# A change to a kernel

A Trainium2 kernel in raw Bass. Each change is traced through the code before it is run; then its result is given, and at the end why.

## The inputs

From the reference program:

~~~python
kernel_name = 'mk_gnn_ffn_d4_gnn_r16_d9afd5'
~~~

The reference program's inputs, by name, type and shape:

~~~text
x: float32 [625, 512]
src: int32 [20000]
dst: int32 [20000]
edge_type_32: int32 [20000]
edge_weight: float32 [20000]
edge_weight1: float32 [20000, 1]
L0_gnn_weight: float32 [8, 512, 512]
L0_gnn_bias: float32 [512]
L0_ffn_Wg: float32 [512, 16]
L0_ffn_bg: float32 [16]
L0_ffn_We: float32 [16, 512, 512]
L0_ffn_be: float32 [16, 512]
L1_gnn_W_conv: float32 [512, 128]
L1_gnn_b_conv: float32 [128]
L1_gnn_W_lin: float32 [128, 512]
L1_gnn_b_lin: float32 [512]
L1_ffn_gate_weight: float32 [1, 512, 8]
L1_ffn_experts: float32 [8, 512, 512]
L2_gnn_bases: float32 [8, 512, 512]
L2_gnn_w_comp: float32 [32, 8]
L2_gnn_h_bias: float32 [512]
L2_ffn_W_ih: float32 [4, 2048, 512]
L2_ffn_W_hh: float32 [4, 2048, 512]
L2_ffn_b_ih: float32 [4, 2048]
L2_ffn_b_hh: float32 [4, 2048]
L2_ffn_W_sel: float32 [4, 1536]
L2_ffn_b_sel: float32 [4]
L3_gnn_W1: float32 [512, 1024]
L3_gnn_att_src1: float32 [4, 256]
L3_gnn_att_dst1: float32 [4, 256]
L3_gnn_b1: float32 [1024]
L3_gnn_W2: float32 [1024, 1024]
L3_gnn_att_src2: float32 [4, 256]
L3_gnn_att_dst2: float32 [4, 256]
L3_gnn_b2: float32 [1024]
L3_gnn_fcW: float32 [1024, 512]
L3_gnn_fcb: float32 [512]
L3_ffn_r_w1: float32 [512, 128]
L3_ffn_r_b1: float32 [128]
L3_ffn_r_w2: float32 [128, 3]
L3_ffn_r_b2: float32 [3]
L3_ffn_wq0: float32 [512, 512]
L3_ffn_wk0: float32 [512, 512]
L3_ffn_wv0: float32 [512, 512]
L3_ffn_wo0: float32 [512, 512]
L3_ffn_wq1: float32 [512, 512]
L3_ffn_wk1: float32 [512, 256]
L3_ffn_wv1: float32 [512, 256]
L3_ffn_wo1: float32 [512, 512]
L3_ffn_wq2: float32 [512, 512]
L3_ffn_wk2: float32 [512, 64]
L3_ffn_wv2: float32 [512, 64]
L3_ffn_wo2: float32 [512, 512]
~~~

## The kernel

This version passes the check below. Parts that the changes do not touch are left out, as marked.

~~~python
from contextlib import ExitStack
import concourse.bass as bass
from concourse import mybir
from concourse.alu_op_type import AluOpType as ALU
F32 = mybir.dt.float32
F16 = mybir.dt.float16
BF16 = mybir.dt.bfloat16
U32 = mybir.dt.uint32
I32 = mybir.dt.int32
ACT = mybir.ActivationFunctionType
X_AXIS = mybir.AxisListType.X
RMAX = bass.bass_isa.ReduceOp.absmax
N = 625
D = 512
R = 125
NT = N // R
KC = D // 128
E = 20000
# ... lines 19 to 25 stand in the diff
def allocate(nc, ctx, I):
    B = Buffers()
    B.I = I
    def sb(name, shape, dt):
        return ctx.enter_context(nc.sbuf_tensor(name, shape, dt))
    def sem(name):
        return ctx.enter_context(nc.semaphore(name))
    B.x = sb("x", [R, NT, D], F32)
    B.xn_full = sb("xn", [128, NT * D], F32)
    B.xn = B.xn_full[0:R, :].rearrange("p (j d) -> p j d", j=NT)
    B.xnT = sb("xnT", [128, KC * N], F32)
    B.ident = sb("ident", [128, 128], F32)
    B.iota_h = sb("iota_h", [R, N], F16)
    B.iota_f = sb("iota_f", [R, N], F32)
    B.ones = sb("ones", [128, 128], F32)
    B.zero = sb("zero", [128, 512], BF16)
    B.srci = sb("srci", [R, ET], I32)
    B.w = sb("w", [R, ET], F32)
    B.srcf = sb("srcf", [R, ET], F32)
    B.dstf = sb("dstf", [R, ET], F32)
    B.cnt = sb("cnt", [R, NT, N], F32)
    B.wdeg = sb("wdeg", [R, NT], F32)
    B.stats = sb("ln_stats_sb", [R, NT, 6], F32)
    B.mv = sb("ln_mv", [R, NT, 2], F32)
    B.var = sb("ln_var_sb", [R, NT], F32)
    B.root = sb("ln_root", [R, NT], F32)
    B.rstd = sb("ln_rstd_sb", [R, NT], F32)
    B.bank = [ctx.enter_context(nc.psum_tensor(f"bank{i}", [128, 512], F32)) for i in range(8)]
    B.ln_stats, B.ln_aggr, B.ln_rstd, B.ln_norm, B.ln_turn, B.ln_xnT, B.ln_var, B.ln_sqrt = [
        sem(n) for n in ("ln_stats", "ln_aggr", "ln_rstd", "ln_norm", "ln_turn", "ln_xnT", "ln_var", "ln_sqrt")]
    B.ln_calls = 0
    return B
def load_constants(nc, B):
    I = B.I
    with ExitStack() as ctx:
        loaded = ctx.enter_context(nc.semaphore("const_loaded"))
# ... lines 62 to 123 left out
def count_edges(nc, ctx, B):
    I = B.I
    def sb(name, shape, dt):
        return here.enter_context(nc.sbuf_tensor(name, shape, dt))
    def sem(name):
        return nc.alloc_semaphore(name)
    (loaded, cast, wsplit, hot_ready, hot_used, wcols, done) = [
        sem("cnt_" + n) for n in "loaded cast wsplit hot_ready hot_used wcols done".split()]
    evac = sem("cnt_evac")
    S = N + 3
    TAIL = S - 512
    with ExitStack() as here:
# ... lines 136 to 180 left out
        def _(pe):
            for i in range(7):
                nc.tensor.matmul(B.bank[i][0:R, :], B.zero[0:R, 0:R], B.zero[0:R, :], start=True, stop=False)
            def add(k, b):
# ... lines 185 to 196 left out
def chebyshev(nc, ctx, B):
    I = B.I
    K = I["L0_gnn_weight"].shape[0]
    def sb(name, shape, dt):
        return here.enter_context(nc.sbuf_tensor(name, shape, dt))
    def sem(name):
        return nc.alloc_semaphore(name)
# ... lines 204 to 207 left out
    w_loaded = (w_loaded0, w_loaded1)
    xnT = B.xnT[:].rearrange("p (c n) -> p c n", c=KC)
    with ExitStack() as here:
        wk = sb("cheb_w", [128, 2, KC, D], F32)
        bias = sb("cheb_bias", [1, D], F32)
# ... lines 213 to 323 left out
def route_expert(nc, ctx, B):
    I = B.I
    EX = I["L0_ffn_Wg"].shape[1]
    def sb(name, shape, dt):
        return here.enter_context(nc.sbuf_tensor(name, shape, dt))
    def sem(name):
        return nc.alloc_semaphore(name)
# ... lines 331 to 334 left out
    xnT = B.xnT[:].rearrange("p (c n) -> p c n", c=KC)
    with ExitStack() as here:
# ... lines 337 to 345 left out
        score = sb("route_score", [1, EX], F32)
        total_e = sb("route_total_e", [1, 1], F32)
        inv = sb("route_inv", [1, 1], F32)
        best = sb("route_best", [1, 8], F32)
        pick = sb("route_pick", [1, 8], U32)
        gate = sb("route_gate", [1, 1], F32)
        gates = sb("route_gates", [R, 1], F32)
# ... lines 353 to 411 left out
SLOTS = 16
LOT = 4
AHEAD = 2
def gcn(nc, ctx, B):
    I = B.I
    H = I["L1_gnn_W_conv"].shape[1]
    def sb(name, shape, dt):
        return here.enter_context(nc.sbuf_tensor(name, shape, dt))
    def sem(name):
        return nc.alloc_semaphore(name)
    (loaded, deg_step, root_done, rsqrt_step, h_done, h_scaled, h_stored, idx_kept, hot_ready,
     hot_used, agg_done, agg_kept, bias_ready, bias_done, out_done) = [sem("gcn_" + n) for n in (
         "loaded deg_step root_done rsqrt_step h_done h_scaled h_stored idx_kept hot_ready "
         "hot_used agg_done agg_kept bias_ready bias_done out_done").split()]
# ... lines 426 to 428 left out
    xnT = B.xnT[:].rearrange("p (c n) -> p c n", c=KC)
    with ExitStack() as here:
# ... lines 431 to 442 left out
        rows = sb("gcn_rows", [R, SLOTS, H], F32)
# ... lines 444 to 467 left out
        def _(dve):
# ... lines 469 to 489 left out
            with dve.Fori(0, ET // SLOTS) as g:
                for i in range(SLOTS):
                    k = g * SLOTS + i
                    dve.wait_ge(hot_used, k + 1)
                    if i % LOT == 0:
                        at = (i + AHEAD * LOT) % SLOTS
# ... lines 496 to 550 left out
def choose_experts(nc, ctx, B):
    I = B.I
    EX = I["L1_ffn_experts"].shape[0]
    ROUNDS = -(-(N // EX) // 8)
    SPARE = 8 * ROUNDS - N // EX
    def sb(name, shape, dt):
        return here.enter_context(nc.sbuf_tensor(name, shape, dt))
    def sem(name):
        return nc.alloc_semaphore(name)
# ... lines 560 to 563 left out
    w_loaded = (w_loaded0, w_loaded1)
    xnT = B.xnT[:].rearrange("p (c n) -> p c n", c=KC)
    with ExitStack() as here:
        wg = sb("choose_wg", [128, KC, EX], F32)
        we = sb("choose_we", [128, 2, KC, D], F32)
        gates = sb("choose_gates", [R, NT, EX], F32)
# ... lines 570 to 577 left out
        order = sb("choose_order", [R, NT, EX], F32)
# ... lines 579 to 687 left out
def relational(nc, ctx, B):
    with nc.sbuf_tensor("rel_largest", [128, L2_BASES + 2], F32) as largest:
        B.largest = largest
        relational_rows(nc, ctx, B)
        relational_sum(nc, ctx, B)
def relational_rows(nc, ctx, B):
    I = B.I
# ... lines 695 to 699 left out
    def sb(name, shape, dt):
        return here.enter_context(nc.sbuf_tensor(name, shape, dt))
    def sem(name):
        return nc.alloc_semaphore(name)
# ... lines 704 to 707 left out
    w_loaded = (w_loaded0, w_loaded1)
# ... lines 709 to 711 left out
    B.rel_h = nc.dram_tensor("rel_h", (N * NR, D), F32, kind="Internal").ap()
    xnT = B.xnT[:].rearrange("p (c n) -> p c n", c=KC)
# ... lines 714 to 834 left out
BUFS = 4
def relational_sum(nc, ctx, B):
    I = B.I
    NR = I["c_w_compT"].shape[1]
    NB = L2_BASES
    def sb(name, shape, dt):
        return here.enter_context(nc.sbuf_tensor(name, shape, dt))
    def sem(name):
        return nc.alloc_semaphore(name)
    (loaded, idx_step, max_step, max_all, scale_step, norm_ready, hi_ready, lo_ready, hot_ready, used, bias_done,
     done) = [sem("sum_" + n) for n in (
         "loaded idx_step max_step max_all scale_step norm_ready hi_ready lo_ready hot_ready used bias_done "
         "done").split()]
    gathered = [sem(f"sum_gathered{i}") for i in range(SLOTS)]
    idx_ready = [sem(f"sum_idx_ready{i}") for i in range(SLOTS // LOT)]
    with ExitStack() as here:
        et = sb("sum_et", [R, ET], I32)
        norm = sb("sum_norm", [R, ET], F32)
        bias = sb("sum_bias", [1, D], F32)
# ... lines 854 to 856 left out
        rows = sb("sum_rows", [R, SLOTS, D], F32)
        parts = sb("sum_parts", [R, BUFS, 2, D], F16)
# ... lines 859 to 865 left out
        scale, inv = bits[0:R, 0:1].bitcast(F32), bits[0:R, 1:2].bitcast(F32)
# ... lines 867 to 886 left out
        def _(dve):
# ... lines 888 to 923 left out
            with dve.Fori(0, ET // SLOTS) as g:
                for i in range(SLOTS):
                    k = dve.snap(g * SLOTS + i)
                    dve.wait_ge(used, k + 1)
                    if i % LOT == 0:
                        at = (i + AHEAD * LOT) % SLOTS
                        nc.vector.tensor_copy(idx[:, at:at + LOT], idx_all[:, bass.ds(k + AHEAD * LOT, LOT)]
                                              ).then_inc(idx_ready[at // LOT], 1)
                    nc.vector.tensor_scalar(hot[:, i % BUFS, :], B.iota_h[:], B.dstf[:, bass.ds(k, 1)], None,
                                            ALU.is_equal).then_inc(hot_ready, 1)
                    dve.wait_ge(hi_ready, k + 1)
                    nc.vector.scalar_tensor_tensor(out=parts[:, i % BUFS, 1, :], in0=rows[:, i, :],
                                                   scalar=norm[:, bass.ds(k, 1)], in1=parts[:, i % BUFS, 0, :],
                                                   op0=ALU.mult, op1=ALU.subtract).then_inc(lo_ready, 1)
            dve.wait_ge(bias_done, 1)
            for m in range(NT):
                nc.vector.tensor_tensor(B.x[:, m, :], B.x[:, m, :], B.bank[NT][0:R, :], ALU.add
                                        ).then_inc(scale_step, 1)
            for m in range(NT):
                dve.wait_ge(scale_step, 8 + m)
                dve.wait_ge(done, m + 1)
                nc.vector.scalar_tensor_tensor(out=B.x[:, m, :], in0=B.bank[m][0:R, :], scalar=inv, in1=B.x[:, m, :],
                                               op0=ALU.mult, op1=ALU.add)
        @block.scalar
        def _(act):
            act.wait_ge(norm_ready, 1)
            with act.Fori(0, ET // SLOTS) as g:
                for i in range(SLOTS):
# ... lines 952 to 957 left out
                    nc.scalar.activation(parts[:, i % BUFS, 0, :], rows[:, i, :], ACT.Copy,
                                         scale=norm[:, bass.ds(k, 1)]).then_inc(hi_ready, 1)
        @block.tensor
        def _(pe):
            pe.wait_ge(loaded, 48)
            nc.tensor.matmul(B.bank[NT][0:R, :], B.ones[0:1, 0:R], bias[:], start=True, stop=True
# ... lines 964 to 967 left out
            with pe.Fori(0, ET // SLOTS) as g:
                for i in range(SLOTS):
                    pe.wait_ge(lo_ready, g * SLOTS + i + 1)
                    pe.wait_ge(hot_ready, g * SLOTS + i + 1)
                    for m in range(NT):
                        for a in range(2):
                            last = nc.tensor.matmul(B.bank[m][0:R, :], hot[:, i % BUFS, m * R:(m + 1) * R],
                                                    parts[:, i % BUFS, a, :], start=False, stop=False)
                    last.then_inc(used, 1)
            for m in range(NT):
                nc.tensor.matmul(B.bank[m][0:R, :], B.zero[0:R, 0:R], B.zero[0:R, :], start=False, stop=True
                                 ).then_inc(done, 1)
# ... lines 980 to 1080 stand in the diff
                                            stop=(c == KC - 1))
            last.then_inc(lx_done, 1)
BLOCKS = CELLS * KC * 4
SHIFT = 2
def lstm(nc, ctx, B):
    lstm_inputs(nc, ctx, B)
    with ExitStack() as here:
        def sb(name, shape, dt):
            return here.enter_context(nc.sbuf_tensor("lstm_" + name, shape, dt))
# ... lines 1090 to 1095 stand in the diff
        split_weights(nc, ctx, B, L)
        lstm_steps(nc, ctx, B, L)
        add_hidden(nc, ctx, B, L)
def split_weights(nc, ctx, B, L):
    I = B.I
    def sb(name, shape, dt):
        return here.enter_context(nc.sbuf_tensor("split_" + name, shape, dt))
    def sem(name):
        return nc.alloc_semaphore("split_" + name)
    (s_loaded, max_step, max_all, scale_step, scale_ready, hi_ready, lo_ready) = [sem(n) for n in (
        "s_loaded max_step max_all scale_step scale_ready hi_ready lo_ready").split()]
    w_loaded = [sem(f"w_loaded{s}") for s in range(CELLS)]
    PER = BLOCKS // CELLS
    parts = L.raw[:].bitcast(F16).rearrange("p n (a k) -> p n a k", a=2)
    with ExitStack() as here:
        mx = sb("mx", [128, CELLS], F32)
# ... lines 1112 to 1117 left out
        scale = bits[:, 0:1].bitcast(F32)
        @block.sync
        def _(sp):
            for s in range(CELLS):
                sp.dma_start(L.raw[:, SHIFT + s * PER:SHIFT + (s + 1) * PER, :], I["c_w_hh"][s]
                             ).then_inc(w_loaded[s], 16)
            sp.dma_start(L.lx, B.lx.rearrange("(a t) s -> a (t s)", a=1)).then_inc(s_loaded, 16)
            sp.dma_start(L.wsel[:], I["c_w_sel_state"]).then_inc(s_loaded, 16)
            sp.wait_ge(s_loaded, 32)
        @block.vector
        def _(dve):
            for s in range(CELLS):
                dve.wait_ge(w_loaded[s], 16)
                nc.vector.tensor_reduce(mx[:, s:s + 1], L.raw[:, SHIFT + s * PER:SHIFT + (s + 1) * PER, :].rearrange(
                    "p n k -> p (n k)"), X_AXIS, ALU.max, apply_absolute_value=True).then_inc(max_step, 1)
            dve.wait_ge(max_step, CELLS)
            nc.vector.tensor_reduce(mx1[:], mx[:], X_AXIS, ALU.max).then_inc(max_step, 1)
            dve.wait_ge(max_all, 1)
            nc.vector.tensor_scalar(expo[:], mxa[:].bitcast(I32), 23, None, ALU.logical_shift_right
                                    ).then_inc(scale_step, 1)
            dve.wait_ge(scale_step, 1)
            nc.vector.tensor_scalar(expo[:], expo[:], 32, None, ALU.max).then_inc(scale_step, 1)
            dve.wait_ge(scale_step, 2)
            nc.vector.tensor_scalar(code[:, 0:1], expo[:], -1.0, 268.0, ALU.mult, ALU.add).then_inc(scale_step, 1)
            nc.vector.tensor_scalar(code[:, 1:2], expo[:], -24.0, None, ALU.add).then_inc(scale_step, 1)
            dve.wait_ge(scale_step, 4)
# ... lines 1144 to 1149 stand in the diff
                                               in1=parts[:, n, 0, :], op0=ALU.mult, op1=ALU.subtract
                                               ).then_inc(lo_ready, 1)
        @block.gpsimd
        def _(pool):
            pool.wait_ge(max_step, CELLS + 1)
            nc.gpsimd.partition_all_reduce(mxa[:], mx1[:], 128, RMAX).then_inc(max_all, 1)
        @block.scalar
        def _(act):
            act.wait_ge(scale_ready, 1)
            for n in range(BLOCKS):
                if n >= SHIFT:
                    act.wait_ge(lo_ready, n - SHIFT + 1)
# ... lines 1162 to 1215 stand in the diff
                pool.wait_ge(h_ready, n)
                nc.gpsimd.tensor_copy(L.h[:, bass.ds(t * 4, 4)], state[:, 4:8]).then_inc(h_kept, 1)
            keep(0, 1)
            with pool.Fori(1, STEPS) as t:
                keep(t, t + 1)
# ... lines 1221 to 1235 stand in the diff
            with act.Fori(1, STEPS - 1) as t:
                activate(act.snap(t + 1))
            activate(STEPS, ahead=False)
        @block.tensor
        def _(pe):
# ... lines 1241 to 1256 stand in the diff
                last.then_inc(score_done, 1)
                keep_clock_up(WARM_PICK - 1)
                pe.wait_ge(init, 1)
                pe.wait_ge(h_lo_ready, t)
                keep_clock_up(1)
                pe.wait_ge(init, 1)
# ... lines 1263 to 1278 stand in the diff
                    with pe.Else():
                        cell(1)
                with pe.Else():
                    with pe.If(s < 3):
# ... lines 1283 to 1308 stand in the diff
                dve.wait_ge(ig_ready, n)
                nc.vector.tensor_tensor(state[:, 0:4], fc[:], ig[:], ALU.add).then_inc(c_ready, 1)
            def weigh_h(n):
                dve.wait_ge(sig_o, n)
                nc.vector.tensor_tensor(h_weight[:], L.wsel[:, :, 4:8], act_out[:, 12:16].rearrange(
                    "p (a k) -> p a k", a=1).to_broadcast((128, CELLS, KC)), ALU.mult).then_inc(h_weight_ready, 1)
            def new_h(n):
                dve.wait_ge(tc_ready, n)
                nc.vector.scalar_tensor_tensor(out=state[:, 4:8], in0=act_out[:, 12:16], scalar=H_SCALE, in1=tc[:],
                                               op0=ALU.mult, op1=ALU.mult).then_inc(h_ready, 1)
                dve.wait_ge(h_ready, n)
                nc.vector.tensor_copy(h_parts[:, :, 0], state[:, 4:8]).then_inc(h_hi_ready, 1)
                dve.wait_ge(h_hi_ready, n)
                nc.vector.tensor_tensor(h_parts[:, :, 1], state[:, 4:8], h_parts[:, :, 0], ALU.subtract
                                        ).then_inc(h_lo_ready, 1)
            def choose(t):
                dve.wait_ge(init, 1)
                dve.wait_ge(score_done, t)
                nc.vector.max(top[:], score).then_inc(top_ready, 1)
                dve.wait_ge(init, 1)
                dve.wait_ge(top_ready, t)
# ... lines 1330 to 1370 stand in the diff
    with nc.Block() as block:
        @block.tensor
        def _(pe):
            for m in range(NT):
                for c in range(KC):
                    last = nc.tensor.transpose(B.bank[m][0:R, c * 128:(c + 1) * 128], h[:, m * R:(m + 1) * R, c],
                                               B.ident[:])
                last.then_inc(turned, 1)
        @block.vector
        def _(dve):
            for m in range(NT):
                dve.wait_ge(turned, m + 1)
                for c in range(KC):
                    x = B.x[:, m, :].rearrange("p (q c r) -> p q c r", q=4, c=KC)[:, :, c, :]
                    nc.vector.scalar_tensor_tensor(
                        out=x, in0=B.bank[m][0:R, c * 128:(c + 1) * 128].rearrange("p (q r) -> p q r", q=4),
                        scalar=1.0 / H_SCALE, in1=x, op0=ALU.mult, op1=ALU.add)
HEADS = 4
HID = 256
HH = HEADS * HID
def graph_attention(nc, ctx, B):
    I = B.I
    with ExitStack() as here:
        def sb(name, shape, dt):
            return here.enter_context(nc.sbuf_tensor(name, shape, dt))
# ... lines 1396 to 1402 left out
        xnT = B.xnT[:].rearrange("p (c n) -> p c n", c=KC)
        gat_layer(nc, ctx, B, G, 1, xnT, KC)
# ... lines 1405 to 1408 left out
def add_self_loops(nc, ctx, B, G):
    loaded, looped = [nc.alloc_semaphore("loops_" + n) for n in ("loaded", "looped")]
# ... lines 1411 to 1423 left out
def gat_layer(nc, ctx, B, G, layer, inT, kc):
    I = B.I
    def sb(name, shape, dt):
        return here.enter_context(nc.sbuf_tensor(f"gat{layer}_" + name, shape, dt))
    def sem(name):
        return nc.alloc_semaphore(f"gat{layer}_" + name)
# ... lines 1430 to 1433 left out
    with ExitStack() as here:
        w = sb("w", [128, kc, HH], F32)
        att = sb("att", [R, 2, HH], F32)
        bias = sb("bias", [R, HH], F32)
# ... lines 1438 to 1448 left out
        inv = sb("inv", [R, 4], F32)
        res = sb("res", [R, 2, HID], F32)
        block = here.enter_context(nc.Block())
        TILES = [(hd, m) for hd in range(HEADS) for m in range(NT)]
# ... lines 1453 to 1562 left out
        def _(dve):
# ... lines 1564 to 1600 left out
            def finish(i):
                hd, m = TILES[i]
                s = slice(i % 4, i % 4 + 1)
                dve.wait_ge(p_ready, i + 1)
                nc.vector.tensor_scalar(total[:, s], total[:, s], 1e-16, None, ALU.add).then_inc(step, 1)
                dve.wait_ge(step, 2 * NT + 2 * i + 1)
                nc.vector.reciprocal(inv[:, s], total[:, s]).then_inc(step, 1)
                dve.wait_ge(step, 2 * NT + 2 * i + 2)
                dve.wait_ge(out_done, i + 1)
                if i >= 2:
                    dve.wait_ge(kept, i - 1)
                nc.vector.scalar_tensor_tensor(out=res[:, i % 2, :], in0=B.bank[6 + i % 2][0:R, 0:HID],
                                               scalar=inv[:, s], in1=bias[:, hd * HID:(hd + 1) * HID],
                                               op0=ALU.mult, op1=ALU.add).then_inc(scaled, 1)
# ... lines 1615 to 1634 left out
def gat_turn(nc, ctx, B, G, layer):
    turned, kept_a, kept_v = [nc.alloc_semaphore(f"gat_turn{layer}_{n}")
# ... lines 1637 to 1660 left out
def gat_head(nc, ctx, B, G):
    I = B.I
    loaded, done = [nc.alloc_semaphore("fc_" + n) for n in ("loaded", "done")]
    C = HH // 128
    with ExitStack() as here:
        w = here.enter_context(nc.sbuf_tensor("fc_w", [128, C, D], F32))
        bias = here.enter_context(nc.sbuf_tensor("fc_bias", [1, D], F32))
# ... lines 1668 to 1686 left out
AH = 8
DK = D // AH
KV = (8, 4, 1)
def routed_attention(nc, ctx, B):
    I = B.I
    NK = len(KV)
    def sb(name, shape, dt):
        return here.enter_context(nc.sbuf_tensor("att_" + name, shape, dt))
    def sem(name):
        return nc.alloc_semaphore("att_" + name)
# ... lines 1697 to 1702 left out
    STAGES = 3
    w_loaded = [sem(f"w_loaded{i}") for i in range(STAGES)]
    xnT = B.xnT[:].rearrange("p (c n) -> p c n", c=KC)
    PAIRS = [(w, i) for w in "qkvo" for i in range(NK)]
    TILES = [(hd, m) for hd in range(AH) for m in range(NT)]
    M = len(TILES)
    with ExitStack() as here:
# ... lines 1710 to 1719 left out
        score = sb("score", [1, 8], F32)
        best = sb("best", [1, 8], F32)
        pick = sb("pick", [1, 8], U32)
# ... lines 1723 to 1735 left out
        inv = sb("inv", [R, 2], F32)
# ... lines 1737 to 1842 left out
        def _(act):
# ... lines 1844 to 1851 left out
            def expo(i):
# ... lines 1853 to 1857 left out
                nc.scalar.activation(p[:, i % 2, 0:500], B.bank[b][0:R, 0:500], ACT.Exp, bias=nmx[:, i % 2:i % 2 + 1],
                                     scale=DK ** -0.5, accum_out=s2[:, i % 2, 0:1])
                nc.scalar.activation(p[:, i % 2, 500:N], B.bank[b + 1][0:R, 0:R], ACT.Exp,
                                     bias=nmx[:, i % 2:i % 2 + 1], scale=DK ** -0.5, accum_out=s2[:, i % 2, 1:2]
# ... lines 1862 to 1882 left out
        def _(pe):
# ... lines 1884 to 1895 left out
            for n in range(2 * KC):
# ... lines 1897 to 1902 left out
                for c in range(KC):
                    wt = wmix[:, which, c, c2 * 128:(c2 + 1) * 128]
# ... lines 1905 to 1967 left out
def store(nc, ctx, B, out):
    stored = nc.alloc_semaphore("out_stored")
    with nc.Block() as block:
        @block.sync
        def _(sp):
            sp.dma_start(out.rearrange("(j p) d -> p j d", p=R), B.x[:]).then_inc(stored, 16)
            sp.wait_ge(stored, 16)
def program(nc, I, out):
    with ExitStack() as ctx:
        B = allocate(nc, ctx, I)
        load_constants(nc, B)
        for stage in (count_edges, chebyshev, route_expert, gcn, choose_experts, relational, lstm, graph_attention,
                      routed_attention):
            if stage is not count_edges:
                layernorm(nc, B)
            with nc.cleanup_on_exit():
                stage(nc, ctx, B)
        store(nc, ctx, B, out)
def lay_out(inputs):
    import numpy as np
    out = {k: np.ascontiguousarray(v) for k, v in inputs.items()}
    out["c_ident"] = np.eye(128, dtype=np.float32)
# ... lines 1990 to 2004 stand in the diff
    out["c_w_sel_state"] = np.ascontiguousarray(np.concatenate([c, h], 2))
    out["c_w_sel_x"] = np.ascontiguousarray(w[:, 1024:].reshape(4, 4, 128).transpose(2, 1, 0))
    return out
def kernel(**inputs):
    import numpy as _np
    import concourse.bacc as _bacc
    from concourse import mybir as _mybir
    from concourse.bass_utils import run_bass_kernel_spmd as _run
    nc = _bacc.Bacc("TRN2", target_bir_lowering=False, num_devices=1)
    arrays, aps = {}, {}
    for name, a in lay_out(inputs).items():
        arrays[f"in_{name}"] = a
        aps[name] = nc.dram_tensor(f"in_{name}", a.shape, _mybir.dt.from_np(a.dtype), kind="ExternalInput").ap()
    out = nc.dram_tensor("out_0", (625, 512), _mybir.dt.from_np(_np.dtype("float32")), kind="ExternalOutput").ap()
# ... lines 2019 to 2021 left out
~~~

## The check

Each version is built for the chip and then run in the instruction-level simulator with its race detector on. The run must end, and the outputs must be finite and agree with the reference within bounds. A version can fail by a data race, a semaphore race, a deadlock, NaN or inf, wrong values, a read of memory that it has not written, or a refusal by the build. The simulator fills memory that was never written with NaN and refuses most reads of bytes that still belong to an earlier tile.

## Change 1, to the kernel above

~~~diff
--- before.py
+++ after.py
@@ -19,7 +19,7 @@
 ET = E // R
 EPS = 1e-5
 BIG = 1e30
-WARM_PICK, WARM_GATES = 4, 4
+WARM_PICK = 4
 H_SCALE = 1024.0
 class Buffers:
     pass
@@ -980,101 +980,120 @@
 STEPS = N
 CELLS = 4
 GC = D // 128 * 4
-CHUNK = 25
-RING = 3 * CHUNK
+GATES = 4
+XG_CHUNK = 5
+XG_SLOTS = 3
+XG_RING = XG_SLOTS * XG_CHUNK
+XG_ROWS = GATES * 4 * 3
 def lstm_inputs(nc, ctx, B):
     I = B.I
     def sb(name, shape, dt):
         return here.enter_context(nc.sbuf_tensor("xg_" + name, shape, dt))
     def sem(name):
         return nc.alloc_semaphore("xg_" + name)
-    (b_loaded, bias_ready, done, kept_a, kept_v, lx_done, lx_kept, lx_stored) = [sem(n) for n in (
-        "b_loaded bias_ready done kept_a kept_v lx_done lx_kept lx_stored").split()]
+    (b_loaded, bias_ready, done, value_ready, hi_ready, rest_ready, mid_ready, lo_ready, lx_done, lx_kept,
+     lx_stored) = [sem(n) for n in (
+         "b_loaded bias_ready done value_ready hi_ready rest_ready mid_ready lo_ready lx_done lx_kept "
+         "lx_stored").split()]
     w_loaded = [sem(f"w_loaded{i}") for i in range(2)]
-    stored = [sem(f"stored{i}") for i in range(2)]
-    B.xg = nc.dram_tensor("lstm_xg", (CELLS, 128, STEPS * GC), F32, kind="Internal").ap()
+    stored = [sem(f"stored{i}") for i in range(4)]
+    GROUPS = GATES * 4
+    TILES = GROUPS * NT
+    B.xg = nc.dram_tensor("lstm_xg", (GROUPS, 3, STEPS, 512), BF16, kind="Internal").ap()
     B.lx = nc.dram_tensor("lstm_lx", (STEPS, CELLS), F32, kind="Internal").ap()
     xnT = B.xnT[:].rearrange("p (c n) -> p c n", c=KC)
-    CUT = 313
-    LOADS = 2 * CELLS
     with ExitStack() as here:
-        w = sb("w", [128, 2, KC, GC // 2, 128], F32)
-        b_ih = sb("b_ih", [128, CELLS * GC], F32)
-        b_hh = sb("b_hh", [128, CELLS * GC], F32)
+        w = sb("w", [128, 2, KC, 512], F32)
+        b_ih = sb("b_ih", [R, GROUPS, 512], F32)
+        b_hh = sb("b_hh", [R, GROUPS, 512], F32)
         ws = sb("ws", [128, KC, CELLS], F32)
         bs = sb("bs", [1, CELLS], F32)
-        g = sb("g", [128, 2, STEPS, GC], F32)
+        value = sb("value", [R, 4, 512], F32)
+        parts = sb("parts", [R, 4, 3, 512], BF16)
         lx = sb("lx_sb", [R, NT, CELLS], F32)
         block = here.enter_context(nc.Block())
         @block.sync
         def _(sp):
-            sp.dma_start(b_ih[:], I["c_b_ih"]).then_inc(b_loaded, 16)
-            sp.dma_start(b_hh[:], I["c_b_hh"]).then_inc(b_loaded, 16)
+            sp.dma_start(w[:, 0], I["c_w_ih"][0]).then_inc(w_loaded[0], 16)
+            sp.dma_start(b_ih[:].rearrange("p g d -> p (g d)"), I["c_b_ih"].rearrange("(a d) -> a d", a=1).to_broadcast((R, 8192))).then_inc(b_loaded, 16)
+            sp.dma_start(b_hh[:].rearrange("p g d -> p (g d)"), I["c_b_hh"].rearrange("(a d) -> a d", a=1).to_broadcast((R, 8192))).then_inc(b_loaded, 16)
             sp.dma_start(ws[:], I["c_w_sel_x"]).then_inc(b_loaded, 16)
             sp.dma_start(bs[:], I["L2_ffn_b_sel"].rearrange("(a s) -> a s", a=1)).then_inc(b_loaded, 16)
-            for n in range(LOADS):
+            for n in range(1, GROUPS):
                 if n >= 2:
-                    sp.wait_ge(done, GC // 2 * (n - 1))
-                sp.dma_start(w[:, n % 2], I["c_w_ih"][n // 2, :, :, n % 2]).then_inc(w_loaded[n % 2], 16)
+                    sp.wait_ge(done, NT * (n - 1))
+                sp.dma_start(w[:, n % 2], I["c_w_ih"][n]).then_inc(w_loaded[n % 2], 16)
             sp.wait_ge(lx_kept, 1)
             sp.dma_start(B.lx.rearrange("(j p) s -> p j s", p=R), lx[:]).then_inc(lx_stored, 16)
             sp.wait_ge(lx_stored, 16)
         @block.gpsimd
         def _(pool):
-            for s in range(CELLS):
-                pool.wait_ge(kept_a, GC * (s + 1))
-                pool.wait_ge(kept_v, GC * (s + 1))
-                pool.dma_start(B.xg[s], g[:, s % 2].rearrange("p t g -> p (t g)")).then_inc(stored[s % 2], 16)
-            for i in range(2):
-                pool.wait_ge(stored[i], 16 * (CELLS // 2))
+            for i in range(TILES):
+                n, m = i // NT, i % NT
+                pool.wait_ge(lo_ready, i + 1)
+                pool.dma_start(B.xg[n, :, m * R:(m + 1) * R, :].rearrange("a t g -> t a g"), parts[:, i % 4]
+                               ).then_inc(stored[i % 4], 16)
+            for k in range(4):
+                pool.wait_ge(stored[k], 16 * (TILES // 4))
         @block.vector
         def _(dve):
+            def take(i):
+                if i >= 4:
+                    dve.wait_ge(lo_ready, i - 3)
+                dve.wait_ge(done, i + 1)
+                nc.vector.tensor_tensor(value[:, i % 4], B.bank[i % 6][0:R, :], b_ih[:, i // NT], ALU.add
+                                        ).then_inc(value_ready, 1)
+            def take_rest(i):
+                dve.wait_ge(hi_ready, i + 1)
+                nc.vector.tensor_tensor(value[:, i % 4], value[:, i % 4], parts[:, i % 4, 0], ALU.subtract
+                                        ).then_inc(rest_ready, 1)
+            def take_lo(i):
+                dve.wait_ge(mid_ready, i + 1)
+                nc.vector.tensor_tensor(parts[:, i % 4, 2], value[:, i % 4], parts[:, i % 4, 1], ALU.subtract
+                                        ).then_inc(lo_ready, 1)
             dve.wait_ge(b_loaded, 64)
             nc.vector.tensor_tensor(b_ih[:], b_ih[:], b_hh[:], ALU.add).then_inc(bias_ready, 1)
             dve.wait_ge(bias_ready, 1)
-            for s in range(CELLS):
-                if s >= 2:
-                    dve.wait_ge(stored[s % 2], 16 * (s // 2))
-                for c in range(GC):
-                    i = s * GC + c
-                    dve.wait_ge(done, i + 1)
-                    nc.vector.tensor_scalar(g[:, s % 2, CUT:STEPS, c], B.bank[2 * (i % 4) + 1][:, 0:STEPS - CUT],
-                                            b_ih[:, i:i + 1], None, ALU.add).then_inc(kept_v, 1)
+            for i in range(TILES + 2):
+                if i < TILES:
+                    take(i)
+                if 1 <= i <= TILES:
+                    take_rest(i - 1)
+                if i >= 2:
+                    take_lo(i - 2)
             dve.wait_ge(lx_done, 1)
-            nc.vector.tensor_copy(lx[:], B.bank[0][0:R, 0:NT * CELLS].rearrange("p (j s) -> p j s", j=NT)
+            nc.vector.tensor_copy(lx[:], B.bank[7][0:R, 0:NT * CELLS].rearrange("p (j s) -> p j s", j=NT)
                                   ).then_inc(lx_kept, 1)
         @block.scalar
         def _(act):
-            act.wait_ge(bias_ready, 1)
-            for s in range(CELLS):
-                if s >= 2:
-                    act.wait_ge(stored[s % 2], 16 * (s // 2))
-                for c in range(GC):
-                    i = s * GC + c
-                    act.wait_ge(done, i + 1)
-                    nc.scalar.activation(g[:, s % 2, 0:CUT, c], B.bank[2 * (i % 4)][:, 0:CUT], ACT.Identity,
-                                         bias=b_ih[:, i:i + 1]).then_inc(kept_a, 1)
+            def keep_hi(i):
+                if i >= 4:
+                    act.wait_ge(stored[i % 4], 16 * (i // 4))
+                act.wait_ge(value_ready, i + 1)
+                nc.scalar.copy(parts[:, i % 4, 0], value[:, i % 4]).then_inc(hi_ready, 1)
+            def keep_mid(i):
+                act.wait_ge(rest_ready, i + 1)
+                nc.scalar.copy(parts[:, i % 4, 1], value[:, i % 4]).then_inc(mid_ready, 1)
+            for i in range(TILES + 1):
+                if i < TILES:
+                    keep_hi(i)
+                if i >= 1:
+                    keep_mid(i - 1)
         @block.tensor
         def _(pe):
-            for i in range(CELLS * GC):
-                n = i // (GC // 2)
-                if i % (GC // 2) == 0:
+            for i in range(TILES):
+                n, m = i // NT, i % NT
+                if m == 0:
                     pe.wait_ge(w_loaded[n % 2], 16 * (n // 2 + 1))
-                if i >= 4:
-                    pe.wait_ge(kept_a, i - 3)
-                    pe.wait_ge(kept_v, i - 3)
+                if i >= 6:
+                    pe.wait_ge(value_ready, i - 5)
                 for c in range(KC):
-                    wt = w[:, n % 2, c, i % (GC // 2), :]
-                    nc.tensor.matmul(B.bank[2 * (i % 4)][:, 0:CUT], wt, xnT[:, c, 0:CUT], start=(c == 0),
-                                     stop=(c == KC - 1))
-                    last = nc.tensor.matmul(B.bank[2 * (i % 4) + 1][:, 0:N - CUT], wt, xnT[:, c, CUT:N],
+                    last = nc.tensor.matmul(B.bank[i % 6][0:R, :], xnT[:, c, m * R:(m + 1) * R], w[:, n % 2, c, :],
                                             start=(c == 0), stop=(c == KC - 1))
                 last.then_inc(done, 1)
             pe.wait_ge(b_loaded, 64)
-            pe.wait_ge(kept_a, CELLS * GC)
-            pe.wait_ge(kept_v, CELLS * GC)
-            for m in range(NT):
-                o = B.bank[0][0:R, m * CELLS:(m + 1) * CELLS]
+            for m in range(NT):
+                o = B.bank[7][0:R, m * CELLS:(m + 1) * CELLS]
                 nc.tensor.matmul(o, B.ones[0:1, 0:R], bs[:], start=True, stop=False)
                 for c in range(KC):
                     last = nc.tensor.matmul(o, xnT[:, c, m * R:(m + 1) * R], ws[:, c, :], start=False,
@@ -1090,6 +1109,7 @@
         L = Buffers()
         L.raw = sb("w", [128, BLOCKS + SHIFT, 512], F32)
         L.inv = sb("inv_scale", [128, 1], F32)
+        L.up = sb("up_scale", [128, 1], F32)
         L.wsel = sb("wsel", [128, CELLS, 8], F32)
         L.lx = B.xn_full[0:1, 0:STEPS * CELLS]
         L.h = B.xnT
@@ -1144,6 +1164,7 @@
             nc.vector.tensor_scalar(bits[:], code[:], 23, None, ALU.logical_shift_left).then_inc(scale_ready, 1)
             dve.wait_ge(scale_ready, 1)
             nc.vector.tensor_copy(L.inv[:], bits[:, 1:2].bitcast(F32)).then_inc(scale_step, 1)
+            nc.vector.tensor_scalar(L.up[:], scale, H_SCALE, None, ALU.mult).then_inc(scale_step, 1)
             for n in range(BLOCKS):
                 dve.wait_ge(hi_ready, n + 1)
                 nc.vector.scalar_tensor_tensor(out=parts[:, n, 1, :], in0=L.raw[:, n + SHIFT, :], scalar=scale,
@@ -1162,54 +1183,59 @@
                 nc.scalar.activation(parts[:, n, 0, :], L.raw[:, n + SHIFT, :], ACT.Copy, scale=scale
                                      ).then_inc(hi_ready, 1)
 def lstm_steps(nc, ctx, B, L):
+    I = B.I
     def sb(name, shape, dt):
         return here.enter_context(nc.sbuf_tensor("step_" + name, shape, dt))
     def sem(name):
         return nc.alloc_semaphore("step_" + name)
-    (init, xg_loaded, input_score_ready, score_done, top_ready, picked, xgs_ready, done_f, done_ig, done_o, summed_f,
-     summed_ig, summed_o, gates_f, gates_ig, gates_o, sig_f, sig_i, tanh_g, sig_o, fc_ready, ig_ready, c_ready,
-     tc_ready, h_weight_ready, h_ready, h_hi_ready, h_lo_ready, h_kept) = [sem(n) for n in (
-         "init xg_loaded input_score_ready score_done top_ready picked xgs_ready done_f done_ig done_o summed_f "
-         "summed_ig summed_o gates_f gates_ig gates_o sig_f sig_i tanh_g sig_o fc_ready ig_ready c_ready "
-         "tc_ready h_weight_ready h_ready h_hi_ready h_lo_ready h_kept").split()]
+    (init, cleared, rows_loaded, rows_ready, xg_loaded, injected, input_score_ready, score_done, top_ready, picked,
+     done_f, done_g, done_i, done_o, summed_f, summed_g, summed_i, summed_o, sig_f, sig_i, tanh_g, sig_o, fc_ready,
+     ig_ready, c_ready, tc_ready, h_weight_ready, h_ready, h_hi_ready, h_lo_ready, h_kept) = [sem(n) for n in (
+         "init cleared rows_loaded rows_ready xg_loaded injected input_score_ready score_done top_ready picked "
+         "done_f done_g done_i done_o summed_f summed_g summed_i summed_o sig_f sig_i tanh_g sig_o fc_ready "
+         "ig_ready c_ready tc_ready h_weight_ready h_ready h_hi_ready h_lo_ready h_kept").split()]
     w = L.raw[:, 0:BLOCKS, :].bitcast(F16).rearrange("p (s c q) (a k) -> p s c q a k", s=CELLS, c=KC, a=2)
-    part_f = (0, 4, B.bank[0], done_f, summed_f, gates_f)
-    part_ig = (4, 12, B.bank[1], done_ig, summed_ig, gates_ig)
-    part_o = (12, 16, B.bank[2], done_o, summed_o, gates_o)
-    parts = (part_f, part_ig, part_o)
-    score = B.bank[3][0:1, 0:8]
-    idle = B.bank[4]
+    part_f = (0, B.bank[0], done_f, summed_f)
+    part_g = (1, B.bank[1], done_g, summed_g)
+    part_i = (2, B.bank[2], done_i, summed_i)
+    part_o = (3, B.bank[3], done_o, summed_o)
+    parts = (part_f, part_g, part_i, part_o)
+    score = B.bank[4][0:1, 0:8]
+    idle = B.bank[5]
+    halves = [(c, a) for c in range(KC) for a in range(2)]
     with ExitStack() as here:
-        xg = sb("xg", [128, CELLS, RING * GC], F32)
-        xgs = sb("xgs", [128, GC], F32)
+        xg = sb("xg", [128, XG_RING * 512], BF16)
+        rows_f = sb("rows_f", [128, GATES, 128], F32)
+        rows = sb("rows", [128, GATES, 128], BF16)
         state = sb("state", [128, 8], F32)
         h_parts = sb("h_parts", [128, KC, 32], F16)
         input_score = sb("input_score", [1, CELLS], F32)
         top = sb("top", [1, 8], F32)
         pick = sb("pick", [1, 8], U32)
         summed = sb("summed", [128, GC], F32)
-        gates = sb("gates", [128, GC], F32)
         act_out = sb("act_out", [128, GC], F32)
         tc = sb("tc", [128, 4], F32)
         h_weight = sb("h_weight", [128, CELLS, KC], F32)
         fc = sb("fc", [128, 4], F32)
         ig = sb("ig", [128, 4], F32)
         block = here.enter_context(nc.Block())
+        xg_rows = B.xg.rearrange("n a t g -> (n a) (t g)")
+        BLOCK = XG_CHUNK * 512
         @block.sync
         def _(sp):
-            for k in range(3):
-                sp.dma_start(xg[:, :, k * CHUNK * GC:(k + 1) * CHUNK * GC],
-                             B.xg[:, :, k * CHUNK * GC:(k + 1) * CHUNK * GC].rearrange("s p g -> p s g")
+            sp.dma_start(rows_f[:], I["c_xg_rows"]).then_inc(rows_loaded, 16)
+            sp.wait_ge(cleared, 1)
+            for k in range(XG_SLOTS):
+                sp.dma_start(xg[0:XG_ROWS, k * BLOCK:(k + 1) * BLOCK], xg_rows[:, k * BLOCK:(k + 1) * BLOCK]
                              ).then_inc(xg_loaded, 16)
                 sp.wait_ge(xg_loaded, 16 * (k + 1))
-            with sp.Fori(3, STEPS // CHUNK) as k:
+            with sp.Fori(XG_SLOTS, STEPS // XG_CHUNK) as k:
                 sp.wait_ge(init, 1)
                 sp.wait_ge(xg_loaded, k * 16)
-                sp.wait_ge(xgs_ready, (k - 2) * CHUNK)
-                sp.dma_start(xg[:, :, bass.ds((k % 3) * (CHUNK * GC), CHUNK * GC)],
-                             B.xg[:, :, bass.ds(k * (CHUNK * GC), CHUNK * GC)].rearrange("s p g -> p s g")
+                sp.wait_ge(injected, (k - (XG_SLOTS - 1)) * XG_CHUNK - 1)
+                sp.dma_start(xg[0:XG_ROWS, bass.ds((k % XG_SLOTS) * BLOCK, BLOCK)], xg_rows[:, bass.ds(k * BLOCK, BLOCK)]
                              ).then_inc(xg_loaded, 16)
-            sp.wait_ge(xg_loaded, STEPS // CHUNK * 16)
+            sp.wait_ge(xg_loaded, STEPS // XG_CHUNK * 16)
         @block.gpsimd
         def _(pool):
             def keep(t, n):
@@ -1221,15 +1247,20 @@
         @block.scalar
         def _(act):
             def activate(n, ahead=True):
-                act.wait_ge(gates_f, n)
-                nc.scalar.activation(act_out[:, 0:4], gates[:, 0:4], ACT.Sigmoid).then_inc(sig_f, 1)
-                act.wait_ge(gates_ig, n)
-                nc.scalar.activation(act_out[:, 4:8], gates[:, 4:8], ACT.Sigmoid).then_inc(sig_i, 1)
-                nc.scalar.activation(act_out[:, 8:12], gates[:, 8:12], ACT.Tanh).then_inc(tanh_g, 1)
+                act.wait_ge(summed_f, n)
+                nc.scalar.activation(act_out[:, 0:4], summed[:, 0:4], ACT.Sigmoid, scale=L.inv[:, 0:1]
+                                     ).then_inc(sig_f, 1)
+                act.wait_ge(summed_g, n)
+                nc.scalar.activation(act_out[:, 4:8], summed[:, 4:8], ACT.Tanh, scale=L.inv[:, 0:1]
+                                     ).then_inc(tanh_g, 1)
+                act.wait_ge(summed_i, n)
+                nc.scalar.activation(act_out[:, 8:12], summed[:, 8:12], ACT.Sigmoid, scale=L.inv[:, 0:1]
+                                     ).then_inc(sig_i, 1)
                 if ahead:
                     nc.scalar.copy(input_score[:], L.lx[:, bass.ds(n * CELLS, CELLS)]).then_inc(input_score_ready, 1)
-                act.wait_ge(gates_o, n)
-                nc.scalar.activation(act_out[:, 12:16], gates[:, 12:16], ACT.Sigmoid).then_inc(sig_o, 1)
+                act.wait_ge(summed_o, n)
+                nc.scalar.activation(act_out[:, 12:16], summed[:, 12:16], ACT.Sigmoid, scale=L.inv[:, 0:1]
+                                     ).then_inc(sig_o, 1)
                 act.wait_ge(c_ready, n)
                 nc.scalar.activation(tc[:], state[:, 0:4], ACT.Tanh).then_inc(tc_ready, 1)
             activate(1)
@@ -1241,16 +1272,36 @@
             def keep_clock_up(products):
                 for _ in range(products):
                     nc.tensor.matmul(idle[:], w[:, 0, 0, 0, 0, 0:128], w[:, 0, 0, 0, 0, :], start=True, stop=True)
+            def inject(part, at, stop):
+                p, bank, _, _ = part
+                return nc.tensor.matmul(bank[:], rows[:, p, :], xg[:, at], start=True, stop=stop)
+            def add_half(part, s, c, a, stop):
+                p, bank, _, _ = part
+                for q in range(4):
+                    last = nc.tensor.matmul(bank[32 * q:32 * q + 32, 128 * s:128 * s + 128], h_parts[:, c, :],
+                                            w[:, s, c, q, a, 128 * p:128 * p + 128], start=False, stop=stop,
+                                            tile_position=(0, 32 * q))
+                return last
             pe.wait_ge(init, 1)
+            pe.wait_ge(rows_ready, 1)
+            pe.wait_ge(xg_loaded, 16)
+            for part in parts:
+                inject(part, slice(0, 512), stop=True).then_inc(part[2], 1)
             with pe.Fori(1, STEPS) as t:
+                pe.wait_ge(xg_loaded, (t // XG_CHUNK + 1) * 16)
+                at = bass.ds((t % XG_RING) * 512, 512)
+                for part in parts:
+                    pe.wait_ge(part[3], t)
+                    last = inject(part, at, stop=False)
+                last.then_inc(injected, 1)
                 pe.wait_ge(init, 1)
                 pe.wait_ge(input_score_ready, t)
                 nc.tensor.matmul(score[:, 0:CELLS], B.ones[0:1, 0:1], input_score[:], start=True, stop=False)
                 pe.wait_ge(c_ready, t)
                 for k in range(KC):
                     nc.tensor.matmul(score[:, 0:CELLS], state[:, k:k + 1], L.wsel[:, :, k], start=False, stop=False)
+                pe.wait_ge(tc_ready, t)
                 pe.wait_ge(h_weight_ready, t)
-                pe.wait_ge(tc_ready, t)
                 for k in range(KC):
                     last = nc.tensor.matmul(score[:, 0:CELLS], tc[:, k:k + 1], h_weight[:, :, k], start=False,
                                             stop=(k == KC - 1))
@@ -1263,16 +1314,10 @@
                 pe.wait_ge(picked, t)
                 s = pe.value_load(pick[0:1, 0:1])
                 def cell(s):
-                    for first, end, bank, done, _, _ in parts:
-                        for c in range(KC):
-                            for a in range(2):
-                                for q in range(4):
-                                    last = nc.tensor.matmul(
-                                        bank[32 * q:32 * q + 32, 0:32 * (end - first)], h_parts[:, c, :],
-                                        w[:, s, c, q, a, 32 * first:32 * end],
-                                        start=(c == 0 and a == 0), stop=(c == KC - 1 and a == 1),
-                                        tile_position=(0, 32 * q))
-                        last.then_inc(done, 1)
+                    for part in parts:
+                        for c, a in halves:
+                            last = add_half(part, s, c, a, stop=(c == KC - 1 and a == 1))
+                        last.then_inc(part[2], 1)
                 with pe.If(s < 2):
                     with pe.If(s < 1):
                         cell(0)
@@ -1283,26 +1328,19 @@
                         cell(2)
                     with pe.Else():
                         cell(3)
-                keep_clock_up(WARM_GATES)
         @block.vector
         def _(dve):
-            def add_rows(part, t):
-                first, end, bank, done, summed_part, _ = part
-                dve.wait_ge(done, t)
-                nc.vector.tensor_reduce(summed[:, first:end], bank[:, 0:32 * (end - first)].rearrange(
+            def add_rows(part, s, n):
+                p, bank, done, summed_part = part
+                dve.wait_ge(done, n)
+                nc.vector.tensor_reduce(summed[:, 4 * p:4 * p + 4], bank[:, bass.ds(s * 128, 128)].rearrange(
                     "p (b r) -> p b r", r=32), X_AXIS, ALU.add, apply_transpose=True).then_inc(summed_part, 1)
-            def add_input(part, t):
-                first, end, _, _, summed_part, gates_part = part
-                dve.wait_ge(summed_part, t)
-                nc.vector.scalar_tensor_tensor(out=gates[:, first:end], in0=summed[:, first:end],
-                                               scalar=L.inv[:, 0:1], in1=xgs[:, first:end], op0=ALU.mult,
-                                               op1=ALU.add).then_inc(gates_part, 1)
             def forget(n):
                 dve.wait_ge(sig_f, n)
                 nc.vector.tensor_tensor(fc[:], act_out[:, 0:4], state[:, 0:4], ALU.mult).then_inc(fc_ready, 1)
             def new_i(n):
+                dve.wait_ge(tanh_g, n)
                 dve.wait_ge(sig_i, n)
-                dve.wait_ge(tanh_g, n)
                 nc.vector.tensor_tensor(ig[:], act_out[:, 4:8], act_out[:, 8:12], ALU.mult).then_inc(ig_ready, 1)
             def new_c(n):
                 dve.wait_ge(fc_ready, n)
@@ -1330,41 +1368,30 @@
                 nc.vector.max_index(pick[:], top[:], score).then_inc(picked, 1)
                 dve.wait_ge(init, 1)
                 dve.wait_ge(picked, t)
-                s = dve.value_load(pick[0:1, 0:1], min_val=0, max_val=CELLS - 1)
-                dve.wait_ge(xg_loaded, (t // CHUNK + 1) * 16)
-                nc.vector.tensor_copy(xgs[:], xg[:, bass.ds(s, 1), bass.ds((t % RING) * GC, GC)]
-                                      ).then_inc(xgs_ready, 1)
-            def finish(t, n):
-                add_rows(part_f, t)
-                dve.wait_ge(xgs_ready, t)
-                add_input(part_f, t)
-                add_rows(part_ig, t)
+                return dve.value_load(pick[0:1, 0:1], min_val=0, max_val=CELLS - 1)
+            def finish(s, t, n):
+                add_rows(part_f, s, n)
+                add_rows(part_g, s, n)
                 forget(n)
-                add_input(part_ig, t)
-                add_rows(part_o, t)
+                add_rows(part_i, s, n)
+                add_rows(part_o, s, n)
                 new_i(n)
-                add_input(part_o, t)
-                dve.wait_ge(h_kept, t)
+                if t is not None:
+                    dve.wait_ge(h_kept, t)
                 new_c(n)
                 weigh_h(n)
                 new_h(n)
+            nc.vector.memset(xg[:], 0.0).then_inc(cleared, 1)
             nc.vector.memset(score, -3e38)
             nc.vector.memset(state[:], 0.0)
             nc.vector.memset(h_parts[:], 0.0).then_inc(init, 1)
             dve.wait_ge(init, 1)
-            dve.wait_ge(xg_loaded, 16)
-            for first, end, _, _, _, gates_part in parts:
-                nc.vector.tensor_copy(gates[:, first:end], xg[:, 0, first:end]).then_inc(gates_part, 1)
-            forget(1)
-            new_i(1)
-            new_c(1)
-            weigh_h(1)
-            new_h(1)
-            choose(1)
-            with dve.Fori(1, STEPS - 1) as t:
-                finish(t, t + 1)
-                choose(t + 1)
-            finish(STEPS - 1, STEPS)
+            dve.wait_ge(rows_loaded, 16)
+            nc.vector.tensor_scalar(rows[:], rows_f[:], L.up[:, 0:1], None, ALU.mult).then_inc(rows_ready, 1)
+            finish(0, None, 1)
+            with dve.Fori(1, STEPS) as t:
+                s = choose(t)
+                finish(s, t, t + 1)
 def add_hidden(nc, ctx, B, L):
     turned = nc.alloc_semaphore("hidden_turned")
     h = L.h[:].rearrange("p (t c) -> p t c", c=KC)
@@ -1990,15 +2017,18 @@
     out["c_w_compT"] = np.ascontiguousarray(out.pop("L2_gnn_w_comp").T)
     out["c_same16"] = np.tile(np.eye(16, dtype=np.float32), (8, 1))
     out["c_sel4"] = np.kron(np.eye(4, dtype=np.float32), np.ones((1, 125), np.float32))
-    order = [1, 0, 2, 3]
+    order = [1, 2, 0, 3]
     w = out.pop("L2_ffn_W_ih").reshape(4, 4, 4, 4, 32, 4, 128)[:, order]
-    w = w.transpose(0, 6, 5, 1, 3, 2, 4).reshape(4, 128, 4, 2, 8, 128)
-    out["c_w_ih"] = np.ascontiguousarray(w)
+    out["c_w_ih"] = np.ascontiguousarray(w.transpose(1, 2, 6, 5, 0, 3, 4).reshape(16, 128, 4, 512))
     w = out.pop("L2_ffn_W_hh").reshape(4, 4, 4, 4, 32, 4, 4, 32)[:, order]
     out["c_w_hh"] = np.ascontiguousarray(w.transpose(0, 5, 7, 6, 2, 1, 3, 4).reshape(4, 128, 16, 512))
     for name in ("b_ih", "b_hh"):
         b = out.pop("L2_ffn_" + name).reshape(4, 4, 4, 4, 32)[:, order]
-        out["c_" + name] = np.ascontiguousarray(b.transpose(2, 4, 0, 1, 3).reshape(128, 64))
+        out["c_" + name] = np.ascontiguousarray(b.transpose(1, 2, 0, 3, 4).reshape(8192))
+    rows = np.zeros((128, 4, 128), np.float32)
+    for n in range(16):
+        rows[3 * n:3 * n + 3, n // 4, 32 * (n % 4)] = 1.0
+    out["c_xg_rows"] = rows
     w = out.pop("L2_ffn_W_sel")
     h, c = (w[:, i * 512:(i + 1) * 512].reshape(4, 4, 4, 32).transpose(1, 3, 0, 2).reshape(128, 4, 4)
             for i in range(2))
~~~

### Trace

1. Hunks in order.
 - Constants: `WARM_GATES` goes.
 - `lstm_inputs`: `CHUNK`/`RING` give way to `XG_CHUNK = 5`, `XG_RING = 15`, `XG_ROWS = 48`. `B.xg` becomes bf16 (16, 3, 625, 512). New `value`, `parts`; banks 0-5 and 7; new semaphores; four `stored`.
 - `lstm`, `split_weights`: `L.up` is added and written.
 - `lstm_steps` head: `part_*` tuples over banks 0-3, score in bank 4, idle in bank 5; `xg`, `rows_f`, `rows`; `xgs` and `gates` go; SP ring rewritten.
 - ACT: reads `summed` with `scale=L.inv`.
 - PE: `inject`, `add_half`, new loop top, `WARM_GATES` call gone.
 - DVE: `add_rows` takes `s`, `add_input` gone, loop reshaped.
 - `lay_out`: new orders for `c_w_ih` and the biases, new `c_xg_rows`.

2. Removed names. `WARM_GATES` was used only in the deleted `keep_clock_up(WARM_GATES)`. `CHUNK`, `RING`, `xgs` and `gates` have no printed use left. `I = B.I` is added for `I["c_xg_rows"]`. The 31 semaphore variables match the 31 names in order.

3. Space. In `lstm_inputs`: w 16384, biases 2 x 32768, value 8192, parts 12288, together 102400 B a partition. The old w 32768 plus g 80000 was larger. In `lstm_steps`: 15360 + 2048 + 1024 = 18432 against the old xg 19200 + 64 + 64. `L.up` adds 4 B before padding. Both shrink.

4. Input weights. Load n=0 goes first; n=1 needs no wait; n=2 waits `done` 5, group 0's five tiles; n=15 waits 70, groups 0..13. PE waits `w_loaded[n % 2]` at `16 * (n // 2 + 1)`, and the next load on that parity cannot start before that group is used. `b_loaded` has four DMAs, 64. Bias sources are (8192,) viewed as [1, 8192] broadcast to 125 rows; a DMA source may repeat, as the Trainium skill's DMA page allows.

5. Input pipeline. PE tile 6 reuses bank 0 after `value_ready` 1, which is take(0). Is `value` overwritten early? take(4) waits `lo_ready` 1, whose chain is take_lo(0) after mid(0), rest(0), hi(0), so all readers of slot 0 have finished. `parts` slot: keep_hi(4) waits `stored[0]` 16; tile 79 waits `stored[3]` 16*19 = 304, its 19 earlier stores. The mid and lo writes follow through `hi_ready`, `rest_ready` and `mid_ready`. Pool's DMA i waits `lo_ready` i+1, which implies all three parts. Each stored semaphore has one DMA in flight.

6. Can this pipeline stick? DVE trip i does take(i), rest(i-1), lo(i-2). ACT trip i does hi(i), mid(i-1). At i=4, take(4) needs lo(0), from DVE trip 2; that needs mid(0), from ACT trip 1, which needs rest(0), from DVE trip 1, which needs hi(0). No cycle. Tails: DVE i=80 does rest(79), i=81 lo(79); ACT i=80 does mid(79). Pool waits 16*20 per slot, and 80 tiles give exactly that.

7. The removed `kept_a`/`kept_v` waits before the lx matmuls guarded bank 0. These now go to bank 7, which no tile touches (i % 6 is at most 5). DVE reads it after `lx_done`. Closed.

8. Layout. W_ih axes are s, gate, q, b, r, chunk, partition. The new transpose gives gate, q, partition, chunk, s, b, r, so group n = 4*gate + q and column 128*s + 32*b + r. The bias transpose (1,2,0,3,4) gives the same. Recurrent weights have columns gate, b, r per q, so `128 * p:128 * p + 128` is gate p. The order [1, 2, 0, 3] is f, g, i, o, and ACT uses Tanh at 4:8 and Sigmoid at 8:12. Agreement holds.

9. Injection. `rows[3n:3n+3, n//4, 32*(n%4)] = 1.0` sends the three bf16 parts of group (p, q) to partition 32q of bank p. The transposed reduce sums each quadrant's 32 rows, of which one has the input, so the input is added once; `h_parts` columns beyond 0 and 1 are zero. Rows 48..127 of `xg` multiply zeros: would NaN times 0 spoil it? `memset(xg[:], 0.0)` covers all 128 partitions, and SP waits `cleared` before loading. PE waits `xg_loaded` 16, which follows that.

10. Scale. `scale` has exponent field 268-e and `inv` e-24, so scale*inv is 2^(268-24-254) = 2^-10. `L.up` = scale*1024 is therefore 1/inv, a power of two, exact in bf16 and, with e at least 32, at most field 246. DVE reads `scale` after `scale_ready`. The added `scale_step` increment comes after the `>= 4` wait. ACT's scale then restores the value; `add_input` is replaced correctly.

11. PSUM bits. `inject` has `start=True` over 512 columns and 128 partitions, so all bits clear and then set; `add_half` with `start=False` adds in its slice. This agrees with the Trainium skill's PSUM page: `first_mm` clears the bank in the quadrants written, and later writes add where bits are set. The four q outputs are different column tiles in different quadrants. In the loop, `stop=False` leaves unchosen slices without a last flag; the same page says `last_mm` has no hardware effect, and DVE reads only the chosen slice, which ended with `stop=True`.

12. Bank order. At t=1 `pe.wait_ge(part[3], t)` needs `summed_*` 1, from DVE's `finish(0, None, 1)`; so the reader has left before the bank is rewritten. `done_*` is 1 after the initial inject and t+1 after cell t; `add_rows(part, s, t+1)` waits that. At t=624 DVE waits 625, reached. While DVE reads bank 0, PE writes banks 1-3; score and idle have banks of their own.

13. Ring. PE at t waits `(t // 5 + 1) * 16`: t=4 wants 16, t=5 wants 32, t=624 wants 2000, and 125 blocks give 2000. SP k=3 waits `injected` 4: slot 0 holds steps 0..4, the initial inject is not counted, and t=4 makes it 4. k=124 waits 609; the slot holds block 121, steps 605..609. Is one increment for four injects enough? It is on the last matmul, and the tensor engine page says MATMULs complete in program order. SP waits each load before the next, so a partial count cannot satisfy a wait.

14. DVE and ACT hazards with `gates` removed. Rewriting `summed[:, 0:4]` at n+1 follows DVE's wait on `sig_f` n; the other three follow `tanh_g`, `sig_i` and `sig_o`. `act_out` rewrites come after `fc_ready`, `ig_ready` and `h_ready` n, waited by DVE. `h_parts` is rewritten after `done_o` n+1, so after all cell reads. `state` is rewritten after `h_kept` t and after PE's later `done_*`. `input_score`, `tc` and `h_weight` are rewritten after later `done_*`, which follow PE's score matmuls.

15. Deadlock in steps. Start: SP needs `cleared`; DVE needs `rows_loaded`; PE needs `rows_ready`; then DVE's finish. None waits on a later one. In trip t PE's inject needs the loaded `xg` block and the sums of step t, before c, tc and h. ACT makes 625 activations, 624 with input scores. PE and DVE each make 624 trips. SP's prefetch for block k needs a step three blocks back. No cycle.

16. Legality. `rows` bf16 with `xg` bf16, K=128, M=128, N=512 fills exactly one bank. `bank[:, bass.ds(s * 128, 128)]` has s in 0..3, within 512, fp32 aligned. Register-held offsets for PE's `xg` operand are new in the printed code; the Trainium skill does not say that they are forbidden to PE. DVE's `take` has one PSUM input. `L.up` and `L.inv` are [128, 1] fp32 scalars.

17. Weighing. No fault was met. The riskiest new access is SP's reload of a ring slot under PE's injects, closed by `sp.wait_ge(injected, (k - (XG_SLOTS - 1)) * XG_CHUNK - 1)`, which matches the last step exactly. Left-over doubt lies with builder treatment of PE's register offset and the unstopped slices. The forecast is a pass.

Verdict before the run: it passes the check (chance of passing: 79 in 100).

### Result

The version passed the check. It also gave the right result on a Trainium2 chip.

## Why change 1 passed

A near version failed with a data race:

~~~text
RaceCondition: Single-core race (core 0)
WRITE(xg_value) without proper synchronization with prior op READ(xg_value) which is DVE instruction #1574, but this WRITE is only synchronized with DVE instructions through #1573.
Prior Instruction I-4729 : DVE TensorTensor wait:S[xg_mid_ready]>=1 out=[dt.bfloat16@xg_parts_set+1024:[[6144, 125], [1, 512]]] in=[dt.float32@xg_value_set:[[2048, 125], [1, 512]], dt.bfloat16@xg_parts_set+512:[[6144, 125], [1, 512]]] op=AluOpType.subtract  update:S[xg_lo_ready]++1
[cut]
~~~

From that version to this one:

~~~diff
--- before.py
+++ after.py
@@ -1039,4 +1039,6 @@
         def _(dve):
             def take(i):
+                if i >= 4:
+                    dve.wait_ge(lo_ready, i - 3)
                 dve.wait_ge(done, i + 1)
                 nc.vector.tensor_tensor(value[:, i % 4], B.bank[i % 6][0:R, :], b_ih[:, i // NT], ALU.add
@@ -1271,7 +1273,7 @@
                 for _ in range(products):
                     nc.tensor.matmul(idle[:], w[:, 0, 0, 0, 0, 0:128], w[:, 0, 0, 0, 0, :], start=True, stop=True)
-            def inject(part, at):
+            def inject(part, at, stop):
                 p, bank, _, _ = part
-                return nc.tensor.matmul(bank[:], rows[:, p, :], xg[:, at], start=True, stop=False)
+                return nc.tensor.matmul(bank[:], rows[:, p, :], xg[:, at], start=True, stop=stop)
             def add_half(part, s, c, a, stop):
                 p, bank, _, _ = part
@@ -1285,5 +1287,5 @@
             pe.wait_ge(xg_loaded, 16)
             for part in parts:
-                inject(part, slice(0, 512)).then_inc(part[2], 1)
+                inject(part, slice(0, 512), stop=True).then_inc(part[2], 1)
             with pe.Fori(1, STEPS) as t:
                 pe.wait_ge(xg_loaded, (t // XG_CHUNK + 1) * 16)
@@ -1291,5 +1293,5 @@
                 for part in parts:
                     pe.wait_ge(part[3], t)
-                    last = inject(part, at)
+                    last = inject(part, at, stop=False)
                 last.then_inc(injected, 1)
                 pe.wait_ge(init, 1)
~~~

The likely weakest place is the reuse of the four `value` slots in `lstm_inputs`. `take(4)` writes slot 0, which `take_lo(0)` reads two trips earlier on the same engine. The race detector does not take issue order on VectorE as ordering those accesses. The Trainium skill says the pipeline drain is no data-visibility fence, but its measured case is a read after a write with no other VectorE instruction between, not this write after a read.

The line that holds is `dve.wait_ge(lo_ready, i - 3)`: at i=4 it needs `lo_ready` 1, incremented by `take_lo(0)` on completion.

The near version lacked that wait. Its message names the earlier read: a subtract with wait `xg_mid_ready` >= 1, reading slot 0 of `xg_value` and updating `xg_lo_ready`. That is `take_lo(0)`, DVE #1574. The write is not named; it is likely `take(4)`, the next writer of slot 0. "Only synchronized ... through #1573" fits: in trip 2 `take_rest(1)` comes just before `take_lo(0)`, and `take_lo(1)`'s wait on `mid_ready` 2 proves `take_rest(1)` finished, but nothing before `take(4)` waits for `take_lo(0)`.

The `stop` edits touch PSUM group flags, not this pair. The deciding rule comes from the message; the skill page states it only for a read after a write. No chip run of the near version is shown.

The trace in hindsight. Step 5 decided it: `take(4)` waits `lo_ready` 1, "so all readers of slot 0 have finished". That is the line the near version lacks. Step 6 rightly shows that the added wait makes no cycle: `take_lo(0)` stands in trip 2, before trip 4. Step 17 names the SP ring reload as the riskiest access, while the near failure was the `value` slot; that reload is closed too (block 124 waits 609, the last step of block 121). The result settles step 17's left-over doubts, about a register offset on PE's `xg` operand and about slices left without a stop, for the simulator and, by the reported run, for the chip. No step rested on left-out lines.

To carry over. When a change adds a rotating buffer that one VectorE instruction reads and a later one overwrites, check that before the overwrite VectorE has a wait from which that last reader's completion follows (on the semaphore it increments, or on one that comes after it), or an explicit drain, since the race detector does not accept the order of issue on the engine.
